# Decayed linear attention between two mixture-of-experts feed-forward passes

A Trainium2 kernel in raw Bass, and a series of changes to it. Each change is traced through the code, then its result is given.

The generators `first`, `second`, `middle` and `last` yield one list of steps, placed by half slots, and every compute engine walks that list through `run`, taking only the steps it has a part in. `middle` is built once for group index 2 and once inside a `Fori` loop. Feed-forward work runs as 14 hidden tiles of up to 128 rows for each of the two passes over a group, with `PG`, `TH`, `HH` and `HL` double-buffered and the combine weights held in the four-slot ring `CBS`. Norm and attention steps share two PSUM banks `T`: `ordered` numbers each use, `s_tr` counts banks filled and `s_tf` counts banks emptied. All other order across engines comes from counting semaphores; within the vector engine it also comes from the drain in `settle()`.

## The inputs

The reference program's inputs, by name, type and shape:

~~~text
L0_attn_x: float32 [4, 1024, 256]
L0_attn_Wq: float32 [256, 256]
L0_attn_Wk: float32 [256, 256]
L0_attn_Wv: float32 [256, 256]
L0_attn_Wg: float32 [256, 16]
L0_attn_bg: float32 [16]
L0_attn_Wo: float32 [256, 256]
L0_attn_bo: float32 [256]
L0_ffn_gate_w: float32 [8, 256]
L0_ffn_w_gate: float32 [8, 256, 176]
L0_ffn_w_up: float32 [8, 256, 176]
L0_ffn_w_down: float32 [8, 176, 256]
L0_ffn_shgate_w: float32 [256]
L0_ffn_shw_gate: float32 [256, 352]
L0_ffn_shw_up: float32 [256, 352]
L0_ffn_shw_down: float32 [352, 256]
~~~

## The kernel

This version passes the check below. Parts that the changes do not touch are left out, as marked.

~~~python
import concourse.bass as bass
from concourse import mybir
from collections import namedtuple
from contextlib import ExitStack
import numpy as np
F32 = mybir.dt.float32
F32R = mybir.dt.float32r
U32 = mybir.dt.uint32
ALU = mybir.AluOpType
ACT = mybir.ActivationFunctionType
AX = mybir.AxisListType
B, L, D = 4, 1024, 256
HEADS, DH = 16, 16
E, HE, HS = 8, 176, 352
P = 128
KD = D // P
GT = 4
GN = GT * P
NT = B * L // P
NG = NT // GT
XR = 4
STAGE = 7 * D
HID = E * HE + HS
FT = -(-HID // P)
HE_ALL = E * HE
NR = E + 2
VW = DH + 2
QKV = 3 * D + HEADS
LN_EPS, DEN_EPS = 1e-5, 1e-6
BETA_MIN, BETA_MAX = 0.8, 0.9995
C_ID = 0
C_IOTA = C_ID + P
C_HALF = C_IOTA + E
C_FIRST = C_HALF + GT
C_CAUSAL = C_FIRST
C_BLOCK = C_CAUSAL + P
C_ROPE = C_BLOCK + 8 * VW
C_PAR = C_ROPE + NT * 16
C_KEEP = C_PAR + 2
C_EXP = C_KEEP + NT
C_ALL = C_EXP + 2 * P
PARTS = ((0, 3), (3, 6), (6, E))
PART_AT = tuple(a * HE // P for a, _ in PARTS)
def constants():
    c = np.zeros((P, C_ALL), np.float32)
    p = np.arange(P)
    c[:, C_ID:C_ID + P] = np.eye(P)
    c[:, C_CAUSAL:C_CAUSAL + P] = p[:, None] <= p[None, :]
    c[:, C_BLOCK:C_BLOCK + 8 * VW] = (p[:, None] // DH) == (np.arange(8 * VW)[None, :] // VW)
    half = DH // 2
    inv = (np.float32(1.0) / np.float32(10000.0) ** (np.arange(half, dtype=np.float32) / np.float32(half))).astype(np.float32)
    ang = (np.arange(L, dtype=np.float32)[:, None] * inv[None, :]).astype(np.float32)
    tab = np.concatenate([np.cos(ang), np.sin(ang)], 1).astype(np.float32)
    tab = tab.reshape(L // P, P, 16).transpose(1, 0, 2)
    c[:, C_ROPE:C_ROPE + NT * 16] = np.tile(tab, (1, B, 1)).reshape(P, NT * 16)
    c[:, C_PAR] = (p // DH) % 2 == 0
    c[:, C_PAR + 1] = (p // DH) % 2 == 1
    c[:, C_IOTA:C_IOTA + E] = np.arange(E)
    c[:, C_KEEP:C_KEEP + NT] = (np.arange(NT) % (L // P)) != L // P - 1
    for h in range(HEADS):
        c[h, C_EXP + h * DH:C_EXP + (h + 1) * DH] = 1.0
    c[:, C_HALF:C_HALF + GT] = -0.5
    return c
def load_parts(j):
    lo, hi = j * P, min(j * P + P, HID)
    cut = [(a, b, e) for e, a, b in ((e, max(lo, e * HE), min(hi, (e + 1) * HE if e < E else HID)) for e in range(E + 1)) if a < b]
    if len(cut) == 1:
        a, b, e = cut[0]
        cut = [(a, (a + b) // 2, e), ((a + b) // 2, b, e)]
    return [(a - lo, b - lo, e) for a, b, e in cut]
def ring(buf, j):
    return (j + FT * buf) % 4
def ring_loads(n, buf, j):
    return 2 * 16 * FT // 4 * (n - buf) + 32 * ((FT * buf + j) // 4 + 1)
Group = namedtuple("Group", "at x")
def group(g):
    return Group(g, g % XR * GT)
def need(eng, sem, value):
    if not isinstance(value, int) or value > 0:
        eng.wait_ge(sem, value)
def bc(ap, axis, n):
    v = ap.unsqueeze(axis)
    s = list(v.shape)
    s[axis] = n
    return v.broadcast_to(s)
USES = {"proj": 2, "turn": 1, "core": 2, "core_1": 1, "core_2": 1, "core_3": 1, "wo_turn": 1, "wo": 1,
        "norm_turn": 2, "norm_first": 1, "norm_last": 1}
U_FIRST = 2 * 4
U_SECOND = 2 * 4 + 2 * 10
U_LOOP = 3 * 4 + GT * 10
NORM = (("norm_stats", 0), ("norm_var", 1), ("norm_scale", 1), ("norm_turn", 2), ("norm_first", 1), ("norm_mid", 2), ("norm_last", 2))
CHUNK = (("proj", 0), ("phi", 1), ("turn", 2), ("core", 1), ("core_1", 1), ("core_2", 1), ("core_3", 1), ("core_4", 1),
         ("attend", 0), ("wo_turn", 1), ("wo", 1))
Norm = namedtuple("Norm", "kind buf r g f prev")
def slots(norms, chunks):
    out = {}
    for at, norm in norms:
        for step, gap in NORM:
            at += gap
            out.setdefault(at, []).append([step, norm])
    for at, g, c in chunks:
        for step, gap in CHUNK:
            at += gap
            out.setdefault(at, []).append([step, g, c])
    for steps in out.values():
        steps.sort(key=lambda s: s[0] in ("norm_stats", "norm_var", "norm_scale"))
    return out
def ordered(hb, table, tiles, tails):
    k = 0
    own = {}
    for half in range(max([*table, *[2 * t + 1 for t in [*tiles, *tails]]]) + 1):
        slot = half // 2
        if half % 2 == 0 and slot in tiles:
            if tiles[slot][2] == 0:
                yield ("spread", *tiles[slot][:2])
            yield ("ffn", *tiles[slot])
        if half % 2:
            yield from tails.get(slot, ())
            if slot in tiles and tiles[slot][2] >= 2:
                yield ("down", tiles[slot][1], tiles[slot][2] - 2)
        for step, who, *c in table.get(half, ()):
            mine = own.setdefault((id(who), *c), {})
            if step in USES:
                mine[step] = k
                k += USES[step]
            yield (step, who, *c, hb, dict(mine))
def tiles_at(slot, buf, n):
    return {slot + j: (buf, n, j) for j in range(FT)}
def tails_at(slot, n, g, final):
    return {slot: [("tail_a", n)], slot + 1: [("tail_b", n, g, final)]}
CH = 7
def first():
    norm = Norm("F1", 0, 0, group(0), 0, None)
    for s in ordered(0, slots([(0, norm)], []), {}, {}):
        yield s
        if s[0] == "norm_scale":
            yield ("routers",)
        if s[0] == "norm_turn":
            yield ("split", 0)
            yield ("split", 1)
    yield ("split", 2)
    splits = {slot: [("split", 3 + k)] for k, slot in enumerate((0, 1, 2, 3, 5, 6, 7, 8))}
    yield from ordered(2, slots([(13, Norm("F1", 1, 1, group(1), 1, None))], []), tiles_at(0, 0, 0), splits)
def second():
    a0, f2 = Norm("A", "A", 2, group(0), None, 0), Norm("F1", 0, 3, group(2), 2, 0)
    yield from ordered(U_FIRST // 2, slots([(4, a0), (15, f2)], [(13 + CH * c, group(0), c) for c in range(2)]),
                       tiles_at(0, 1, 1), tails_at(0, 0, group(0), False))
def loop_base(i):
    return (i - 2) * (U_LOOP // 2) + (U_FIRST + U_SECOND) // 2
def middle(i, back3, back2, back1, this, ahead):
    norms = [(CH + 2, Norm("A", "A", 3 * i - 2, back1, None, i - 1)),
             (2 * CH + 4, Norm("F2", 1, 3 * i - 1, back2, 2 * i - 1, 2 * i - 3)),
             (32, Norm("F1", 0, 3 * i, ahead, 2 * i, 2 * i - 2))]
    chunks = [(0, back2, 2), (CH, back2, 3), (28, back1, 0), (42, back1, 1)]
    tiles = tiles_at(0, 0, 2 * i - 2) | tiles_at(FT, 1, 2 * i - 1)
    tails = tails_at(0, 2 * i - 3, back1 if back3 is None else back3, back3 is not None) | tails_at(FT, 2 * i - 2, this, False)
    yield from ordered(loop_base(i), slots(norms, chunks), tiles, tails)
def last():
    i = NG - 1
    g3, g2, g1, g0 = (group(i - k) for k in (3, 2, 1, 0))
    c1 = 2 * CH + 2
    c0 = c1 + 4 * CH + 2
    t1, t0 = 2 * FT + 1, 3 * FT + 3
    norms = [(c1 - 8, Norm("A", "A", 3 * i - 2, g1, None, i - 1)),
             (c1 + 2, Norm("F2", 1, 3 * i - 1, g2, 2 * i - 1, 2 * i - 3)),
             (c0 - 8, Norm("A", "A", 3 * i, g0, None, i)),
             (c1 + 4 * CH + 4, Norm("F2", 0, 3 * i + 1, g1, 2 * i, 2 * i - 2)),
             (c0 + 4 * CH + 4, Norm("F2", 1, 3 * i + 2, g0, 2 * i + 1, 2 * i - 1))]
    chunks = [(0, g2, 2), (CH, g2, 3)] + [(at + CH * c, g, c) for at, g in ((c1, g1), (c0, g0)) for c in range(GT)]
    tiles = tiles_at(0, 0, 2 * i - 2) | tiles_at(FT, 1, 2 * i - 1) | tiles_at(t1, 0, 2 * i) | tiles_at(t0, 1, 2 * i + 1)
    tails = (tails_at(0, 2 * i - 3, g3, True) | tails_at(FT, 2 * i - 2, g0, False) | tails_at(2 * FT, 2 * i - 1, g2, True)
             | tails_at(t1 + FT, 2 * i, g1, True) | tails_at(t0 + FT, 2 * i + 1, g0, True))
    yield from ordered(loop_base(i), slots(norms, chunks), tiles, tails)
def run(eng, parts):
    def do(step, *a):
        if step in parts:
            parts[step](*a)
    for s in [*first(), *second(), *middle(2, None, *(group(g) for g in range(4)))]:
        do(*s)
    with eng.Fori(3, NG - 1) as i:
        gs = [Group(i + k, eng.snap((i + k) % XR * GT)) for k in (-3, -2, -1, 0, 1)]
        for s in middle(i, *gs):
            do(*s)
    for s in last():
        do(*s)
def build(nc, x_d, wq_d, wk_d, wv_d, wg_d, bg_d, wo_d, bo_d, gw_d, eg_d, eu_d, ed_d, sgw_d, sg_d, su_d, sd_d, c_d, comb_d, out_d):
    ctx = ExitStack()
    with ctx:
        def sb(name, shape, dt=F32):
            return ctx.enter_context(nc.sbuf_tensor(name, shape, dt))
        def pb(name):
            return ctx.enter_context(nc.psum_tensor(name, [P, 512], F32))
        def sem(name):
            return ctx.enter_context(nc.semaphore(name))
        X = sb("X", [P, XR * GT, D])
        CN = sb("CN", [P, C_ALL])
        WG = [sb(f"WG{k}", [P, KD, HID], F32R) for k in "hl"]
        WU = [sb(f"WU{k}", [P, KD, HID], F32R) for k in "hl"]
        WD = [sb(f"WD{k}", [P, FT, D], F32R) for k in "hl"]
        WP = [sb(f"WP{k}", [P, KD, QKV], F32R) for k in "hl"]
        WO = [sb(f"WO{k}", [P, KD, D], F32R) for k in "hl"]
        R32 = sb("R32", [P, KD, NR])
        WR = sb("WR", [P, KD, 2 * NR], F32R)
        BO = sb("BO", [P, D])
        HBG = sb("HBG", [HEADS, 1])
        ST = sb("ST", [P, GT, 6])
        MV = sb("MV", [P, GT, 2])
        XN = sb("XN", [P, GT, D])
        VE = sb("VE", [P, GT])
        RS = sb("RS", [P, GT])
        XT = {k: [sb(f"XT{k}{h}", [P, KD, GN], F32R) for h in "hl"] for k in (0, 1, "A")}
        LG = sb("LG", [P, GT, NR])
        TOP = sb("TOP", [P, GT, 8])
        IDX = sb("IDX", [P, GT, 8], U32)
        IDF = sb("IDF", [P, GT, 2])
        GAP = sb("GAP", [P, GT])
        E2 = sb("E2", [P, GT])
        SGT = sb("SGT", [P, GT])
        DEN2 = sb("DEN2", [P, GT])
        W12 = sb("W12", [P, 2, GT])
        HOT = sb("HOT", [P, 2, GT, E])
        CMB = sb("CMB", [P, GT, NR])
        CT = sb("CT", [NR, GN])
        CBS = [sb(f"CBS{k}", [P, GN]) for k in range(4)]
        TH = [sb(f"TH{k}", [P, GN]) for k in range(2)]
        HH = [sb(f"HH{k}", [P, GN], F32R) for k in range(2)]
        HL = [sb(f"HL{k}", [P, GN], F32R) for k in range(2)]
        BT = sb("BT", [HEADS, GN])
        ZR = sb("ZR", [HEADS, P])
        DP = sb("DP", [HEADS, GN])
        DEC = sb("DEC", [P, GT, 2 * HEADS])
        PT = sb("PT", [P, 2, GT])
        SCRATCH = sb("SCRATCH", [P, 2 * STAGE])
        STG = [SCRATCH[:, k * STAGE:(k + 1) * STAGE] for k in range(2)]
        RC, RT, QK0, QK1 = (SCRATCH[:, k * 2 * D:(k + 1) * 2 * D] for k in range(4))
        QK = [QK0, QK1]
        AM1 = SCRATCH[:, 8 * D:10 * D].rearrange("p (h t) -> p h t", h=4)
        VA = [sb(f"VA{k}", [P, HEADS, VW]) for k in range(2)]
        QT, KT0, KT1 = (SCRATCH[:, (10 + k) * D:(11 + k) * D].rearrange("p (a t) -> p a t", a=2) for k in range(3))
        KT = [KT0, KT1]
        AM = [sb("AM0", [P, 4, P]), AM1]
        S = sb("S", [P, 2, 8 * VW])
        DS = sb("DS", [P, 2, 8 * VW])
        DN = sb("DN", [P, HEADS])
        RD = sb("RD", [P, HEADS])
        Y = sb("Y", [P, HEADS, DH])
        YT = [sb(f"YT{k}", [P, KD, P], F32R) for k in "hl"]
        T = [pb(f"T{k}") for k in range(2)]
        T2 = pb("T2")
        PG, PU = [pb(f"PG{k}") for k in range(2)], pb("PU")
        PY = [pb(f"PY{k}") for k in range(2)]
# ... lines 252 to 262 left out
        s_var, s_rstd, s_xn, s_xh = sem("var"), sem("rstd"), sem("xn"), sem("xt_high")
        s_gap, s_e2, s_comb, s_spread = sem("gap"), sem("top2_exp"), sem("comb"), sem("comb_stored")
        s_cl = [sem(f"comb{k}_loaded") for k in range(4)]
        s_g, s_th, s_u, s_w, s_s = (sem(n) for n in (
            "gate", "gate_tanh", "up", "up_weighted", "gate_silu"))
        s_h, s_hh, s_hl, s_down, s_yr = (sem(n) for n in (
            "hidden", "hidden_high", "hidden_low", "down", "y_added"))
        s_dp, s_dec, s_boa = sem("decay"), sem("decay_turned"), sem("bo_added")
# ... lines 271 to 277 left out
        def kcols(w, k):
            return w[k * P:(k + 1) * P, :]
        def hidden_piece(w, s, dst, a, b):
            n = (b - a) * HE
            full = n + (HS if b == E else 0)
            ld = []
            for k in range(KD):
                ld.append(((P, k * full, k * full + n, b - a), w[a:b, k * P:(k + 1) * P, :].rearrange("e p h -> p e h")))
                if b == E:
                    ld.append(((P, k * full + n, (k + 1) * full, 0), kcols(s, k)))
            return ld, [(P, 0, KD * full, dst[0][:, :, a * HE:a * HE + full], dst[1][:, :, a * HE:a * HE + full])]
        edf = ed_d.rearrange("e h d -> (e h) d")
        def down_piece(t0, t1):
            if t1 * P <= HE_ALL:
                return ([((P, 0, (t1 - t0) * D, t1 - t0), edf[t0 * P:t1 * P, :].rearrange("(t p) d -> p t d", p=P))],
                        [(P, 0, (t1 - t0) * D, WD[0][:, t0:t1, :], WD[1][:, t0:t1, :])])
            ne, ns = HE_ALL // P - t0, HS // P
            rest = HS - ns * P
            m = ne + ns
            return ([((P, 0, ne * D, ne), edf[t0 * P:HE_ALL, :].rearrange("(t p) d -> p t d", p=P)),
                     ((P, ne * D, m * D, ns), sd_d[0:ns * P, :].rearrange("(t p) d -> p t d", p=P)),
                     ((rest, m * D, (m + 1) * D, 0), sd_d[ns * P:HS, :])],
                    [(P, 0, m * D, WD[0][:, t0:t0 + m, :], WD[1][:, t0:t0 + m, :]),
                     (rest, m * D, (m + 1) * D, WD[0][0:rest, t0 + m, :], WD[1][0:rest, t0 + m, :])])
        pieces = []
        for n, (a, b) in enumerate(PARTS):
# ... lines 304 to 308 left out
        pieces.append(([((P, 0, KD * D, KD), wo_d.rearrange("(k p) n -> p k n", p=P))],
                       [(P, 0, KD * D, WO[0][:, :, :], WO[1][:, :, :])]))
        staged = [0, 0]
        arrive = []
# ... lines 313 to 316 left out
        def split_by(k):
            return sum(splits[:k + 1])
        def shaped(ap, like):
            if len(like.shape) == 2:
                return ap
            return ap.rearrange("p (a b) -> p a b", a=like.shape[1])
# ... lines 323 to 352 left out
        def _(pool):
# ... lines 354 to 365 left out
            def low(m, j):
                h = HID - j * P if j == FT - 1 else P
                pool.wait_ge(s_hh, m + 1)
                need(pool, s_down, m - 1)
                nc.gpsimd.tensor_tensor(HL[j % 2][0:h, :], TH[j % 2][0:h, :], HH[j % 2][0:h, :].bitcast(F32),
                                        ALU.subtract).then_inc(s_hl, 1)
            def norm_var(norm, hb, u):
                pool.wait_ge(s_var, norm.r + 1)
                nc.gpsimd.tensor_tensor(RS[:, :], VE[:, :], CN[:, C_HALF:C_HALF + GT], ALU.pow).then_inc(s_rstd, 1)
            def norm_scale(norm, hb, u):
                if norm.kind == "A":
                    pool.wait_ge(s_xn, norm.r + 1)
                    pool.wait_ge(s_bo, 16)
                    v = X[:, bass.ds(norm.g.x, GT), :]
                    nc.gpsimd.tensor_tensor(v, v, bc(BO[:, :], 1, GT), ALU.add).then_inc(s_boa, 1)
            def ffn(buf, n, j):
                h = HID - j * P if j == FT - 1 else P
                m = n * FT + j
                if j > 0:
                    low(m - 1, j - 1)
                pool.wait_ge(s_s, m + 1)
                pool.wait_ge(s_w, m + 1)
                nc.gpsimd.tensor_tensor(TH[j % 2][0:h, :], TH[j % 2][0:h, :], CBS[ring(buf, j)][0:h, :],
                                        ALU.mult).then_inc(s_h, 1)
            def proj(g, c, hb, u):
                pool.wait_ge(s_rt, g.at * GT + c + 1)
                nc.gpsimd.tensor_tensor(RC[:, :], RC[:, :], RT[:, :], ALU.add).then_inc(s_ro, 1)
            def tail_a(n):
                low(n * FT + FT - 1, FT - 1)
            pool.sem_inc(s_ro, 1)
            run(pool, {"norm_var": norm_var, "norm_scale": norm_scale, "ffn": ffn, "proj": proj, "tail_a": tail_a})
        @block.scalar
        def _(act):
            act.wait_ge(s_const, 16)
            def routers():
                act.wait_ge(s_small, 80)
                nc.scalar.activation(WR[:, :, 0:NR], R32[:, :, :], ACT.Copy).then_inc(s_hi, 1)
            def split(k):
                act.wait_ge(s_stage[k % 2], arrive[k])
                for rows, a, b, hi, lo in pieces[k][1]:
                    nc.scalar.activation(hi, shaped(STG[k % 2][0:rows, a:b], hi), ACT.Copy).then_inc(s_hi, 1)
            def copy_high(m, j):
                h = HID - j * P if j == FT - 1 else P
                act.wait_ge(s_h, m + 1)
                need(act, s_down, m - 1)
                nc.scalar.activation(HH[j % 2][0:h, :], TH[j % 2][0:h, :], ACT.Copy).then_inc(s_hh, 1)
            def ready(u, hb):
                act.wait_ge(s_tr[u % 2], hb + u // 2 + 1)
            def norm_turn(norm, hb, u):
                for k in range(KD):
                    n = u["norm_turn"] + k
                    ready(n, hb)
                    if k == 0 and norm.prev is not None:
                        if norm.kind == "A":
                            need(act, s_qk, norm.prev * GT)
                        else:
                            act.wait_ge(s_u, norm.prev * FT + FT)
                    nc.scalar.activation(XT[norm.buf][0][:, k, :], T[n % 2][:, :], ACT.Copy).then_inc(s_xh, 1)
            def norm_first(norm, hb, u):
                if norm.kind == "A":
                    n = u["norm_first"]
                    ready(n, hb)
                    nc.scalar.activation(BT[:, :], T[n % 2][0:HEADS, :], ACT.Tanh, bias=HBG[:, 0:1],
                                         scale=0.5).then_inc(s_tf[n % 2], 1)
                else:
                    act.wait_ge(s_gap, norm.f + 1)
                    nc.scalar.activation(E2[:, :], GAP[:, :], ACT.Exp)
                    nc.scalar.activation(SGT[:, :], LG[:, :, E], ACT.Tanh, scale=0.5).then_inc(s_e2, 1)
            def norm_last(norm, hb, u):
                n = u["norm_last"]
                ready(n, hb)
                if norm.kind == "A":
                    nc.scalar.activation(DEC[:, :, 0:HEADS], T[n % 2][:, 0:GT * HEADS].rearrange("p (c h) -> p c h", c=GT),
                                         ACT.Copy).then_inc(s_dec, 1)
                else:
                    need(act, s_spread, 16 * norm.f)
                    nc.scalar.activation(CT[:, :], T[n % 2][0:NR, :], ACT.Copy).then_inc(s_tf[n % 2], 1)
                    act.wait_ge(s_tf[n % 2], hb + n // 2 + 1)
                    act.dma_start(comb_d[norm.buf, :, :], CT[:, :]).then_inc(s_spread, 16)
            def ffn(buf, n, j):
                h = HID - j * P if j == FT - 1 else P
                m = n * FT + j
                if j > 0:
                    copy_high(m - 1, j - 1)
                    if j + 2 < FT:
                        load_comb(buf, n, j + 2)
                act.wait_ge(s_g, m + 1)
                need(act, s_hl, m - 1)
                nc.scalar.activation(TH[j % 2][0:h, :], PG[j % 2][0:h, :], ACT.Tanh, scale=0.5).then_inc(s_th, 1)
            def load_comb(buf, n, j):
                k = ring(buf, j)
                for a, b, e in load_parts(j):
                    act.dma_start(CBS[k][a:b, :], comb_d[buf, e:e + 1, :].broadcast_to([b - a, GN])).then_inc(s_cl[k], 16)
            def spread(buf, n):
                act.wait_ge(s_spread, 16 * n + 16)
                need(act, s_h, n * FT - 1)
                for j in range(3):
                    load_comb(buf, n, j)
            def proj(g, c, hb, u):
                q = g.at * GT + c
                n = u["proj"] + 1
                ready(n, hb)
                act.wait_ge(s_av, q * 4 + 4)
                nc.scalar.activation(VA[c % 2][:, :, 0:DH], T[n % 2][:, 0:D].rearrange("p (h d) -> p h d", h=HEADS),
                                     ACT.Copy).then_inc(s_tf[n % 2], 1)
            def phi(g, c, hb, u):
                act.wait_ge(s_mn, g.at * GT + c + 1)
                nc.scalar.activation(RT[:, :], RT[:, :], ACT.Exp).then_inc(s_ex, 1)
            def turn(g, c, hb, u):
                n = u["turn"]
                if isinstance(g.at, int) and g.at == 0 and c == 0:
                    act.wait_ge(s_tables, 16)
                ready(n, hb)
                act.wait_ge(s_av, (g.at * GT + c) * 4 + 8)
                t = T[n % 2][:, :].rearrange("p (a b t) -> p a b t", a=2, b=2)
                nc.scalar.activation(QT[:, :, :], t[:, 0], ACT.Copy)
                nc.scalar.activation(KT[0][:, :, :], t[:, 1], ACT.Copy, scale=CN[:, C_PAR:C_PAR + 1])
                nc.scalar.activation(KT[1][:, :, :], t[:, 1], ACT.Copy, scale=CN[:, C_PAR + 1:C_PAR + 2]).then_inc(s_tf[n % 2], 1)
            def wo_turn(g, c, hb, u):
                n = u["wo_turn"]
                ready(n, hb)
                nc.scalar.activation(YT[0][:, :, :], T[n % 2][:, 0:D].rearrange("p (k t) -> p k t", k=KD),
                                     ACT.Copy).then_inc(s_yhi, 1)
            def tail_a(n):
                copy_high(n * FT + FT - 1, FT - 1)
            run(act, {"routers": routers, "split": split, "norm_turn": norm_turn, "norm_first": norm_first, "norm_last": norm_last,
                      "spread": spread, "ffn": ffn, "proj": proj, "phi": phi, "turn": turn, "wo_turn": wo_turn, "tail_a": tail_a})
        @block.vector
        def _(dve):
            v = nc.vector
            v.memset(R32[:, :, :], 0.0).then_inc(s_prep, 1)
            def settle():
                dve.drain()
            def split(k):
                done = split_by(k - 1)
                for rows, a, b, hi, lo in pieces[k][1]:
                    done += 1
                    dve.wait_ge(s_hi, done + 1)
                    v.tensor_tensor(lo, shaped(STG[k % 2][0:rows, a:b], hi), hi.bitcast(F32), ALU.subtract).then_inc(s_lo, 1)
            def routers():
                dve.wait_ge(s_small, 80)
                v.tensor_scalar(HBG[:, :], HBG[:, :], 0.5, None, ALU.mult)
                dve.wait_ge(s_hi, 1)
                v.tensor_tensor(WR[:, :, NR:2 * NR], R32[:, :, :], WR[:, :, 0:NR].bitcast(F32), ALU.subtract).then_inc(s_wready, 1)
            def ready(u, hb):
                dve.wait_ge(s_tr[u % 2], hb + u // 2 + 1)
            def norm_stats(norm, hb, u):
                g = norm.g
                settle()
                if norm.kind == "F1":
                    if isinstance(g.at, int) and g.at == 0:
                        dve.wait_ge(s_x0, 16)
                    elif isinstance(g.at, int) and g.at == 1:
                        dve.wait_ge(s_x1, 16)
                    else:
                        dve.wait_ge(s_xrest, 16 * g.at - 16)
                for c in range(GT):
                    v.bn_stats(ST[:, c, :], X[:, g.x + c, :])
            def norm_var(norm, hb, u):
                settle()
                for c in range(GT):
                    v.bn_aggr(MV[:, c, :], ST[:, c, :])
                settle()
                v.tensor_scalar(VE[:, :], MV[:, :, 1], LN_EPS, None, ALU.add).then_inc(s_var, 1)
            def norm_scale(norm, hb, u):
                dve.wait_ge(s_rstd, norm.r + 1)
                for c in range(GT):
                    last = v.tensor_scalar(XN[:, c, :], X[:, norm.g.x + c, :], MV[:, c, 0:1], RS[:, c:c + 1],
                                           ALU.subtract, ALU.mult)
                last.then_inc(s_xn, 1)
            def norm_turn(norm, hb, u):
                for k in range(KD):
                    n = u["norm_turn"] + k
                    dve.wait_ge(s_xh, norm.r * KD + k + 1)
                    v.tensor_tensor(XT[norm.buf][1][:, k, :], T[n % 2][:, :], XT[norm.buf][0][:, k, :].bitcast(F32),
                                    ALU.subtract).then_inc(s_tf[n % 2], 1)
            def norm_first(norm, hb, u):
                n = u["norm_first"]
                if norm.kind == "A":
                    dve.wait_ge(s_tf[n % 2], hb + n // 2 + 1)
# ... lines 546 to 571 left out
                for k in range(2):
                    v.tensor_tensor(HOT[:, k], bc(CN[:, C_IOTA:C_IOTA + E], 1, GT), bc(IDF[:, :, k], 2, E), ALU.is_equal)
            def norm_mid(norm, hb, u):
                if norm.kind == "A":
                    return
# ... lines 577 to 586 left out
                v.tensor_tensor(CMB[:, :, 0:E], HOT[:, 0], HOT[:, 1], ALU.add).then_inc(s_comb, 1)
            def norm_last(norm, hb, u):
                if norm.kind == "A":
                    n = u["norm_last"]
                    if isinstance(norm.r, int) and norm.r == 2:
                        dve.wait_ge(s_tables, 16)
                    dve.wait_ge(s_dec, norm.g.at + 1)
                    ready(n, hb)
                    v.tensor_tensor(PT[:, :, :], T[n % 2][:, P:P + 2 * GT].rearrange("p (a c) -> p a c", a=2),
                                    bc(CN[:, bass.ds(norm.g.at * GT + C_KEEP, GT)], 1, 2), ALU.mult).then_inc(s_tf[n % 2], 1)
                    v.reciprocal(DEC[:, :, HEADS:2 * HEADS], DEC[:, :, 0:HEADS])
            def ffn(buf, n, j):
                h = HID - j * P if j == FT - 1 else P
                m = n * FT + j
                dve.wait_ge(s_th, m + 1)
                v.scalar_tensor_tensor(TH[j % 2][0:h, :], TH[j % 2][0:h, :], 1.0, PG[j % 2][0:h, :], ALU.add, ALU.mult).then_inc(s_s, 1)
                k = ring(buf, j)
                dve.wait_ge(s_cl[k], ring_loads(n, buf, j))
                dve.wait_ge(s_u, m + 1)
                v.tensor_tensor(CBS[k][0:h, :], PU[0:h, :], CBS[k][0:h, :], ALU.mult).then_inc(s_w, 1)
            def tail_b(n, g, final):
                dve.wait_ge(s_down, n * FT + FT)
                for b in range(2):
                    xv = X[:, bass.ds(g.x + 2 * b, 2), :]
                    last = v.tensor_tensor(xv, PY[b][:, :].rearrange("p (t d) -> p t d", t=2), xv, ALU.add)
                    if b == 1:
                        last.then_inc(s_yr, 1)
                if final:
                    settle()
                    v.sem_inc(s_out, 1)
# ... lines 617 to 632 left out
            def phi(g, c, hb, us):
                q = g.at * GT + c
                dve.wait_ge(s_ro, q + 2)
                v.tensor_scalar(RT[:, :], RC[:, :], 0.0, None, ALU.min).then_inc(s_mn, 1)
                dve.wait_ge(s_ex, q + 1)
                v.scalar_tensor_tensor(RC[:, :], RC[:, :], 0.0, RT[:, :], ALU.max, ALU.add)
# ... lines 639 to 645 left out
            def masked(q, b, n, hb):
                ready(n, hb)
                dve.wait_ge(s_av, q * 4 + b + 7)
                v.tensor_tensor(AM[b % 2][:, :, :], T[n % 2][:, :].rearrange("p (h t) -> p h t", h=4),
                                bc(CN[:, C_CAUSAL:C_CAUSAL + P], 1, 4), ALU.mult).then_inc(s_tf[n % 2], 1)
            def core(g, c, hb, us):
                q = g.at * GT + c
                n = us["core"]
                ready(n, hb)
                v.tensor_tensor(DS[:, :, :], T[n % 2][:, 0:16 * VW].rearrange("p (a n) -> p a n", a=2), block2,
                                ALU.mult).then_inc(s_tf[n % 2], 1)
                masked(q, 0, n + 1, hb)
            def core_1(g, c, hb, us):
                masked(g.at * GT + c, 1, us["core_1"], hb)
                v.tensor_tensor(DS[:, :, :], S[:, :, :], DS[:, :, :], ALU.add)
            def core_2(g, c, hb, us):
                q = g.at * GT + c
                masked(q, 2, us["core_2"], hb)
                settle()
                dve.wait_ge(s_inter, q + 1)
                for a in range(2):
                    last = v.tensor_scalar(S[:, a, :], DS[:, a, :], PT[:, a, c:c + 1], None, ALU.mult)
                last.then_inc(s_st, 1)
            def core_3(g, c, hb, us):
                masked(g.at * GT + c, 3, us["core_3"], hb)
            def attend(g, c, hb, us):
                q = g.at * GT + c
                dve.wait_ge(s_av, q * 4 + 12)
                o = T2[:, 0:HEADS * VW].rearrange("p (h d) -> p h d", d=VW)
                v.tensor_scalar(DN[:, :], o[:, :, DH], DEN_EPS, None, ALU.add)
                settle()
                v.reciprocal(RD[:, :], DN[:, :])
                settle()
                v.tensor_tensor(Y[:, :, :], o[:, :, 0:DH], bc(RD[:, :], 2, DH), ALU.mult).then_inc(s_or, 1)
            def wo_turn(g, c, hb, us):
                q = g.at * GT + c
                n = us["wo_turn"]
                dve.wait_ge(s_yhi, q + 1)
                v.tensor_tensor(YT[1][:, :, :], T[n % 2][:, 0:D].rearrange("p (k t) -> p k t", k=KD),
                                YT[0][:, :, :].bitcast(F32), ALU.subtract).then_inc(s_tf[n % 2], 1)
            def wo(g, c, hb, us):
                n = us["wo"]
                dve.wait_ge(s_boa, g.at + 1)
                ready(n, hb)
                xv = X[:, g.x + c, :]
                v.tensor_tensor(xv, T[n % 2][:, 0:D], xv, ALU.add).then_inc(s_tf[n % 2], 1)
            v.sem_inc(s_st, 1)
            v.sem_inc(s_or, 1)
            run(dve, {"routers": routers, "split": split, "norm_stats": norm_stats, "norm_var": norm_var, "norm_scale": norm_scale,
                      "norm_turn": norm_turn, "norm_first": norm_first, "norm_mid": norm_mid, "norm_last": norm_last, "ffn": ffn, "tail_b": tail_b,
                      "proj": proj, "phi": phi, "core": core, "core_1": core_1, "core_2": core_2, "core_3": core_3,
                      "attend": attend, "wo_turn": wo_turn, "wo": wo})
        @block.tensor
        def _(pe):
            mm = nc.tensor.matmul
            PASSES = ((0, 0), (0, 1), (1, 0))
            def fresh(u, hb):
                need(pe, s_tf[u % 2], hb + u // 2)
            def taken(u, hb):
                pe.wait_ge(s_tf[u % 2], hb + u // 2 + 1)
            def routers():
                pe.wait_ge(s_wready, 1)
            def norm_turn(norm, hb, us):
                pe.wait_ge(s_xn, norm.r + 1)
                for k in range(KD):
                    u = us["norm_turn"] + k
                    fresh(u, hb)
                    for c in range(GT):
                        last = nc.tensor.transpose(T[u % 2][:, c * P:(c + 1) * P], XN[:, c, k * P:(k + 1) * P], ident)
                    last.then_inc(s_tr[u % 2], 1)
            def norm_first(norm, hb, us):
                kind = norm.kind
                u = us["norm_first"]
                taken(us["norm_turn"] + (us["norm_turn"] + u + 1) % 2, hb)
                fresh(u, hb)
                if kind == "A":
# ... lines 722 to 735 left out
                last.then_inc(s_tr[u % 2], 1)
            def norm_last(norm, hb, us):
                u = us["norm_last"]
                fresh(u, hb)
                if norm.kind == "A":
# ... lines 741 to 754 left out
            def down(n, j):
                h = HID - j * P if j == FT - 1 else P
                m = n * FT + j
                pe.wait_ge(s_hl, m + 1)
                if isinstance(n, int) and n == 0 and j in PART_AT:
                    pe.wait_ge(s_lo, split_by(3 * PART_AT.index(j) + 2))
                if j == 0:
                    need(pe, s_yr, n)
                for t in range(GT):
                    for i, (a, b) in enumerate(PASSES):
# ... lines 765 to 768 left out
            def ffn(buf, n, j):
                h = HID - j * P if j == FT - 1 else P
                m = n * FT + j
                col = slice(j * P, j * P + h)
                if isinstance(n, int) and n == 0 and j in PART_AT:
                    pe.wait_ge(s_lo, split_by(3 * PART_AT.index(j) + 1))
                for w, out, free, before, ready in ((WG, PG[j % 2], s_s, 1, s_g), (WU, PU, s_w, 0, s_u)):
                    need(pe, free, m - before)
                    i = 0
                    for k in range(KD):
                        for a, b in PASSES:
                            last = mm(out[0:h, :], w[b][:, k, col], XT[buf][a][:, k, :], start=i == 0, stop=i == 3 * KD - 1)
                            i += 1
                    last.then_inc(ready, 1)
            def proj(g, c, hb, us):
                for u, n0, n1 in ((us["proj"], 0, 2 * D), (us["proj"] + 1, 2 * D, 3 * D)):
                    fresh(u, hb)
                    i = 0
                    for k in range(KD):
                        for a, b in PASSES:
                            last = mm(T[u % 2][:, 0:n1 - n0], XT["A"][a][:, k, c * P:(c + 1) * P], WP[b][:, k, n0:n1],
                                      start=i == 0, stop=i == 3 * KD - 1)
                            i += 1
                    last.then_inc(s_tr[u % 2], 1)
            def turn(g, c, hb, us):
                u = us["turn"]
                pe.wait_ge(s_qk, g.at * GT + c + 1)
                fresh(u, hb)
                for b in range(4):
                    last = nc.tensor.transpose(T[u % 2][:, b * P:(b + 1) * P], QK[c % 2][:, b * P:(b + 1) * P], ident)
                last.then_inc(s_tr[u % 2], 1)
            def scores(b, u, hb):
                fresh(u, hb)
                row = 32 * b
                for i in range(4):
                    last = mm(T[u % 2][:, i * P:(i + 1) * P], KT[i % 2][row:row + 32, i // 2, :],
                              QT[row:row + 32, i // 2, :], start=True, stop=True)
                last.then_inc(s_tr[u % 2], 1)
            def values(c, b, u, hb):
                taken(u, hb)
                for i in range(4):
                    hd = 8 * (i // 2) + 2 * b + i % 2
                    last = mm(T2[:, hd * VW:(hd + 1) * VW], AM[b % 2][:, i, :], VA[c % 2][:, hd, :], start=False,
                              stop=hd == HEADS - 1, skip_group_check=True)
                last.then_inc(s_av, 1)
# ... lines 814 to 829 left out
            def core_1(g, c, hb, us):
                values(c, 0, us["core"] + 1, hb)
                scores(1, us["core_1"], hb)
            def core_2(g, c, hb, us):
                values(c, 1, us["core_1"], hb)
                scores(2, us["core_2"], hb)
            def core_3(g, c, hb, us):
                values(c, 2, us["core_2"], hb)
                scores(3, us["core_3"], hb)
            def core_4(g, c, hb, us):
                values(c, 3, us["core_3"], hb)
            def wo_turn(g, c, hb, us):
                u = us["wo_turn"]
                pe.wait_ge(s_or, g.at * GT + c + 2)
                fresh(u, hb)
                yv = Y[:, :, :].rearrange("p h d -> p (h d)")
                for k in range(KD):
                    last = nc.tensor.transpose(T[u % 2][:, k * P:(k + 1) * P], yv[:, k * P:(k + 1) * P], ident)
                last.then_inc(s_tr[u % 2], 1)
            def wo(g, c, hb, us):
                u = us["wo"]
                if (us["wo_turn"] - u) % 2:
                    taken(us["wo_turn"], hb)
                fresh(u, hb)
                i = 0
                for k in range(KD):
                    for a, b in PASSES:
                        last = mm(T[u % 2][:, 0:D], YT[a][:, k, :], WO[b][:, k, :], start=i == 0, stop=i == 3 * KD - 1)
                        i += 1
                last.then_inc(s_tr[u % 2], 1)
            def tail_a(n):
                down(n, FT - 2)
            def tail_b(n, g, final):
                down(n, FT - 1)
            pe.sem_inc(s_av, 8)
            pe.wait_ge(s_const, 16)
            run(pe, {"routers": routers, "norm_turn": norm_turn, "norm_first": norm_first, "norm_last": norm_last, "ffn": ffn, "tail_a": tail_a,
                     "tail_b": tail_b, "down": down, "proj": proj, "turn": turn, "core": core, "core_1": core_1, "core_2": core_2,
                     "core_3": core_3, "core_4": core_4, "wo_turn": wo_turn, "wo": wo})
_INS = ["L0_attn_x", "L0_attn_Wq", "L0_attn_Wk", "L0_attn_Wv", "L0_attn_Wg", "L0_attn_bg", "L0_attn_Wo", "L0_attn_bo",
        "L0_ffn_gate_w", "L0_ffn_w_gate", "L0_ffn_w_up", "L0_ffn_w_down", "L0_ffn_shgate_w", "L0_ffn_shw_gate",
        "L0_ffn_shw_up", "L0_ffn_shw_down"]
def kernel(**inputs):
    import concourse.bacc as _bacc
    from concourse.bass_utils import run_bass_kernel_spmd as _run
    nc = _bacc.Bacc("TRN2", target_bir_lowering=False, num_devices=1)
    arrays, args = {}, []
    for name in _INS:
        a = np.ascontiguousarray(inputs[name])
        arrays[f"in_{name}"] = a
        args.append(nc.dram_tensor(f"in_{name}", a.shape, mybir.dt.from_np(a.dtype), kind="ExternalInput").ap())
    c = constants()
    arrays["in_constants"] = c
    args.append(nc.dram_tensor("in_constants", c.shape, F32, kind="ExternalInput").ap())
    args.append(nc.dram_tensor("combine", (2, NR, GN), F32).ap())
    args.append(nc.dram_tensor("out", (B, L, D), F32, kind="ExternalOutput").ap())
# ... lines 886 to 889 left out
~~~

## The check

Each version is built for the chip and then run in the instruction-level simulator with its race detector on. The run must end, and the outputs must be finite and agree with the reference within bounds. A version can fail by a data race (a PSUM bank conflict among them), a semaphore race, a deadlock, NaN or inf, wrong values, a read of memory that it has not written, or a refusal by the build. The simulator fills memory that was never written with NaN and refuses most reads of bytes that still belong to an earlier tile.

## Change 1, to the kernel above

This one passes the check and is taken as given; later changes start from it.

~~~diff
--- before.py
+++ after.py
@@ -92,6 +92,7 @@
 CHUNK = (("proj", 0), ("phi", 1), ("turn", 2), ("core", 1), ("core_1", 1), ("core_2", 1), ("core_3", 1), ("core_4", 1),
          ("attend", 0), ("wo_turn", 1), ("wo", 1))
 Norm = namedtuple("Norm", "kind buf r g f prev")
+WO = sum(gap for _, gap in CHUNK)
 def slots(norms, chunks):
     out = {}
     for at, norm in norms:
@@ -128,7 +129,7 @@
     return {slot + j: (buf, n, j) for j in range(FT)}
 def tails_at(slot, n, g, final):
     return {slot: [("tail_a", n)], slot + 1: [("tail_b", n, g, final)]}
-CH = 7
+CH = 6
 def first():
     norm = Norm("F1", 0, 0, group(0), 0, None)
     for s in ordered(0, slots([(0, norm)], []), {}, {}):
@@ -148,8 +149,8 @@
 def loop_base(i):
     return (i - 2) * (U_LOOP // 2) + (U_FIRST + U_SECOND) // 2
 def middle(i, back3, back2, back1, this, ahead):
-    norms = [(CH + 2, Norm("A", "A", 3 * i - 2, back1, None, i - 1)),
-             (2 * CH + 4, Norm("F2", 1, 3 * i - 1, back2, 2 * i - 1, 2 * i - 3)),
+    norms = [(CH, Norm("A", "A", 3 * i - 2, back1, None, i - 1)),
+             (CH + WO, Norm("F2", 1, 3 * i - 1, back2, 2 * i - 1, 2 * i - 3)),
              (32, Norm("F1", 0, 3 * i, ahead, 2 * i, 2 * i - 2))]
     chunks = [(0, back2, 2), (CH, back2, 3), (28, back1, 0), (42, back1, 1)]
     tiles = tiles_at(0, 0, 2 * i - 2) | tiles_at(FT, 1, 2 * i - 1)
@@ -160,12 +161,12 @@
     g3, g2, g1, g0 = (group(i - k) for k in (3, 2, 1, 0))
     c1 = 2 * CH + 2
     c0 = c1 + 4 * CH + 2
-    t1, t0 = 2 * FT + 1, 3 * FT + 3
+    t1, t0 = 2 * FT + 0, 3 * FT + 2
     norms = [(c1 - 8, Norm("A", "A", 3 * i - 2, g1, None, i - 1)),
-             (c1 + 2, Norm("F2", 1, 3 * i - 1, g2, 2 * i - 1, 2 * i - 3)),
+             (CH + WO, Norm("F2", 1, 3 * i - 1, g2, 2 * i - 1, 2 * i - 3)),
              (c0 - 8, Norm("A", "A", 3 * i, g0, None, i)),
-             (c1 + 4 * CH + 4, Norm("F2", 0, 3 * i + 1, g1, 2 * i, 2 * i - 2)),
-             (c0 + 4 * CH + 4, Norm("F2", 1, 3 * i + 2, g0, 2 * i + 1, 2 * i - 1))]
+             (c1 + 3 * CH + WO, Norm("F2", 0, 3 * i + 1, g1, 2 * i, 2 * i - 2)),
+             (c0 + 3 * CH + WO, Norm("F2", 1, 3 * i + 2, g0, 2 * i + 1, 2 * i - 1))]
     chunks = [(0, g2, 2), (CH, g2, 3)] + [(at + CH * c, g, c) for at, g in ((c1, g1), (c0, g0)) for c in range(GT)]
     tiles = tiles_at(0, 0, 2 * i - 2) | tiles_at(FT, 1, 2 * i - 1) | tiles_at(t1, 0, 2 * i) | tiles_at(t0, 1, 2 * i + 1)
     tails = (tails_at(0, 2 * i - 3, g3, True) | tails_at(FT, 2 * i - 2, g0, False) | tails_at(2 * FT, 2 * i - 1, g2, True)
@@ -445,13 +446,13 @@
             def ffn(buf, n, j):
                 h = HID - j * P if j == FT - 1 else P
                 m = n * FT + j
+                act.wait_ge(s_g, m + 1)
+                need(act, s_hl, m - 1)
+                nc.scalar.activation(TH[j % 2][0:h, :], PG[j % 2][0:h, :], ACT.Tanh, scale=0.5).then_inc(s_th, 1)
                 if j > 0:
                     copy_high(m - 1, j - 1)
                     if j + 2 < FT:
                         load_comb(buf, n, j + 2)
-                act.wait_ge(s_g, m + 1)
-                need(act, s_hl, m - 1)
-                nc.scalar.activation(TH[j % 2][0:h, :], PG[j % 2][0:h, :], ACT.Tanh, scale=0.5).then_inc(s_th, 1)
             def load_comb(buf, n, j):
                 k = ring(buf, j)
                 for a, b, e in load_parts(j):
~~~

## Change 2, on top of change 1

~~~diff
--- before.py
+++ after.py
@@ -144,7 +144,7 @@
     yield from ordered(2, slots([(13, Norm("F1", 1, 1, group(1), 1, None))], []), tiles_at(0, 0, 0), splits)
 def second():
     a0, f2 = Norm("A", "A", 2, group(0), None, 0), Norm("F1", 0, 3, group(2), 2, 0)
-    yield from ordered(U_FIRST // 2, slots([(4, a0), (15, f2)], [(13 + CH * c, group(0), c) for c in range(2)]),
+    yield from ordered(U_FIRST // 2, slots([(3, a0), (15, f2)], [(13 + CH * c, group(0), c) for c in range(2)]),
                        tiles_at(0, 1, 1), tails_at(0, 0, group(0), False))
 def loop_base(i):
     return (i - 2) * (U_LOOP // 2) + (U_FIRST + U_SECOND) // 2
~~~

The change starts the attention norm of group 0 in `second` one half earlier, at half 3 instead of 4. Two things are to be checked: whether `norm_stats` reads `X` for group 0 only after `tail_b` of tile 0 has added `PY` to it, and whether the earlier norm steps leave every `T` use in an order that `s_tr` and `s_tf` can satisfy on all engines.

`tails_at(0, 0, group(0), False)` puts `tail_b` in slot 1, and `ordered` yields tails in the odd half, here half 3. In that half the code runs `yield from tails.get(slot, ())` before it walks `table.get(half, ())`. The vector engine therefore waits for `s_down` at 14, adds both `PY` banks into `X`, and only then enters `norm_stats`. That step opens with `settle()`, and the Trainium skill's PSUM page says a drain waits for the engine to go fully idle. `bn_stats` reads the finished sums.

The A norm now has `norm_turn` at 7, `norm_first` at 8 and `norm_last` at 12. The first chunk's `proj` is at 13 and the F1 `norm_turn` at 19, so the A norm keeps uses 0 to 3 and `proj` keeps 4 and 5. With `hb` 4, `fresh` asks `s_tf` for 5 at uses 2 and 3, supplied by the vector part of `norm_turn`. It asks for 6 at uses 4 and 5, supplied by the scalar Tanh and the vector `PT` product. Every supplier stands in an earlier step, so no engine waits on a later one.

Verdict: it passes the check.

Result: the version passed the check.

## Change 3, on top of change 1

~~~diff
--- before.py
+++ after.py
@@ -88,7 +88,7 @@
 U_FIRST = 2 * 4
 U_SECOND = 2 * 4 + 2 * 10
 U_LOOP = 3 * 4 + GT * 10
-NORM = (("norm_stats", 0), ("norm_var", 1), ("norm_scale", 1), ("norm_turn", 2), ("norm_first", 1), ("norm_mid", 2), ("norm_last", 2))
+NORM = (("norm_stats", 0), ("norm_var", 1), ("norm_scale", 2), ("norm_turn", 2), ("norm_first", 1), ("norm_mid", 2), ("norm_last", 2))
 CHUNK = (("proj", 0), ("phi", 1), ("turn", 2), ("core", 1), ("core_1", 1), ("core_2", 1), ("core_3", 1), ("core_4", 1),
          ("attend", 0), ("wo_turn", 1), ("wo", 1))
 Norm = namedtuple("Norm", "kind buf r g f prev")
~~~

The change widens the gap between `norm_var` and `norm_scale` to two halves, so every later step of each norm placed through `slots` moves one half later. Two things are to be checked: whether vector `proj` in `second` still follows the `s_tables` wait in `norm_last` before reading `CN` tables, and whether in `last` each A norm's `norm_last` completes `DEC` before its group's first `phi`.

In `second` the A norm sits at 4 and the gaps through `norm_last` now add to 10, so `dve.wait_ge(s_tables, 16)` is issued in half 14, after `proj` in half 13. Vector `proj` is not printed, so what it waits on for itself cannot be read here. The second place decides on its own.

In `last`, `c1` is 14 and its A norm starts at 6. `norm_last` falls in half 16, while the first chunk of group 6 has `proj` in 14 and `phi` in 15. No printed attention step reads `DEC`, and `QK` still has to be written from `RC` before `turn`, so the unprinted end of `phi` must hold the read. The vector engine thus reads `DEC` in `phi`, passes the `ffn` of half 16, and then runs `v.reciprocal(DEC[:, :, HEADS:2 * HEADS], DEC[:, :, 0:HEADS])`. The printed `ffn` and `norm_last` hold no `settle()`. `norm_last` waits on `s_dec` and `s_tr`, which report the scalar and tensor engines' own `norm_last`; PE's wait for this chunk's `s_qk` comes in `turn`, half 17.

The write of `DEC` is unordered against that read, which is a data race. On a chip the values would be wrong too, since `phi` precedes the reciprocals it needs.

Verdict: it fails with a data race.

Result: the version failed with a data race.

~~~text
RaceCondition: Single-core race (core 0)
WRITE(DEC) without proper synchronization with prior op READ(DEC) which is DVE instruction #1466, but this WRITE is only synchronized with DVE instructions through #1465.
Prior Instruction I-4952 : DVE TensorTensor wait:S[scores_used]>=100 out=[dt.float32@SCRATCH_set+1024:[[3584, 128], [1, 512]]] in=[dt.float32@SCRATCH_set:[[3584, 128], [1, 512]], dt.float32@DEC_set:[[128, 128], [1, 32], [0, 16]]] op=AluOpType.mult  update:S[qk_scaled]++1
Current Instruction I-4961 : DVE Reciprocal out=[dt.float32@DEC_set+16:[[128, 128], [32, 4], [1, 16]]] in=[dt.float32@DEC_set:[[128, 128], [32, 4], [1, 16]]] 
~~~

## Change 4, on top of change 1

~~~diff
--- before.py
+++ after.py
@@ -159,9 +159,9 @@
 def last():
     i = NG - 1
     g3, g2, g1, g0 = (group(i - k) for k in (3, 2, 1, 0))
-    c1 = 2 * CH + 2
-    c0 = c1 + 4 * CH + 2
-    t1, t0 = 2 * FT + 0, 3 * FT + 2
+    c1 = 2 * CH + 3
+    c0 = c1 + 4 * CH + 3
+    t1, t0 = 2 * FT + 0, 3 * FT + 1
     norms = [(c1 - 8, Norm("A", "A", 3 * i - 2, g1, None, i - 1)),
              (CH + WO, Norm("F2", 1, 3 * i - 1, g2, 2 * i - 1, 2 * i - 3)),
              (c0 - 8, Norm("A", "A", 3 * i, g0, None, i)),
~~~

The change moves the chunks of the last two groups in `last` later, by one and two halves, with norms that follow them, and starts the final tile one slot earlier. Two things are to be checked: whether each F2 `norm_stats` reads `X` after the `wo` sharing its half, and whether the final tile's first `ffn`, now ahead of `tail_b` for tile `2 * i`, finds its `XT`, `CBS` and `TH` buffers ready.

`c1` is 15 and `c0` is 42, so the last chunks of the three groups start at 6, 33 and 60 and their `wo` steps fall in halves 16, 43 and 70. The F2 norms are placed in the same three halves. `slots` sorts `norm_stats` behind `wo` within a half, and its `settle()` drains the `wo` write before `bn_stats` reads `X`.

Tile 15 starts in slot 43: `ffn` is in half 86, after `tail_a` of tile 14 in 85 and before its `tail_b` in 87. `XT[1]` is filled at 74, and PE's `norm_first` at 75 waits through `taken` and `fresh` for both halves of it. `spread` waits for `s_spread` at 256, the sixteenth store, and `s_h` at 209; it loads ring slots 2, 3 and 0, last used by hidden tiles 206 to 208. Tanh 210 needs `s_hl` at 209, raised in half 82. `tail_b` needs `s_hl` at 210, raised by `tail_a`, and `copy_high(211)`, which reuses `HH[1]`, waits for `s_down` at 210. Every buffer is free in time.

Verdict: it passes the check.

Result: the version passed the check.
